# A change to a kernel

A Trainium2 kernel in raw Bass. Each change is traced through the code before it is run; then its result is given, and at the end why.

## The inputs

From the reference program:

~~~python
kernel_name = 'mk_decoder_postln_d2_seqx_r4_07c817'
~~~

The reference program's inputs, by name, type and shape:

~~~text
x: float32 [16, 256, 256]
ctx_1024: float32 [16, 256, 256]
L0_attn_wq: float32 [256, 64]
L0_attn_bq: float32 [64]
L0_attn_wqc: float32 [64, 128]
L0_attn_bqc: float32 [128]
L0_attn_wqr: float32 [256, 128]
L0_attn_bqr: float32 [128]
L0_attn_wkv: float32 [256, 64]
L0_attn_bkv: float32 [64]
L0_attn_wkr: float32 [256, 128]
L0_attn_bkr: float32 [128]
L0_attn_wkc: float32 [64, 128]
L0_attn_bkc: float32 [128]
L0_attn_wv: float32 [64, 256]
L0_attn_bv: float32 [256]
L0_attn_wo: float32 [256, 256]
L0_attn_bo: float32 [256]
L0_xattn_wq: float32 [256, 256]
L0_xattn_wk: float32 [256, 256]
L0_xattn_wv: float32 [256, 256]
L0_xattn_wo: float32 [256, 256]
L0_ffn_w_gate: float32 [1024, 256]
L0_ffn_w_up: float32 [1024, 256]
L0_ffn_w_down: float32 [256, 1024]
L1_attn_norm_scale: float32 [256]
L1_attn_in_w: float32 [512, 256]
L1_attn_in_b: float32 [512]
L1_attn_dw_w: float32 [256, 1, 3]
L1_attn_dw_b: float32 [256]
L1_attn_pw_w: float32 [256, 256]
L1_attn_pw_b: float32 [256]
L1_attn_f_win: float32 [64, 256]
L1_attn_f_wout: float32 [256, 64]
L1_attn_f_logA: float32 [64]
L1_attn_f_B: float32 [64]
L1_attn_f_C: float32 [64]
L1_attn_f_logdt: float32 []
L1_attn_b_win: float32 [64, 256]
L1_attn_b_wout: float32 [256, 64]
L1_attn_b_logA: float32 [64]
L1_attn_b_B: float32 [64]
L1_attn_b_C: float32 [64]
L1_attn_b_logdt: float32 []
L1_attn_out_w: float32 [256, 256]
L1_attn_out_b: float32 [256]
L1_xattn_W_q: float32 [256, 256]
L1_xattn_b_q: float32 [256]
L1_xattn_W_k: float32 [256, 256]
L1_xattn_b_k: float32 [256]
L1_xattn_W_v: float32 [256, 256]
L1_xattn_b_v: float32 [256]
L1_ffn_w1_w: float32 [1024, 256]
L1_ffn_w1_s: float32 [1024]
L1_ffn_w2_w: float32 [1024, 256]
L1_ffn_w2_s: float32 [1024]
L1_ffn_h1_w: float32 [1024, 1024]
L1_ffn_h1_s: float32 [1024]
L1_ffn_h2_w: float32 [1024, 1024]
L1_ffn_h2_s: float32 [1024]
L1_ffn_w3_w: float32 [256, 1024]
L1_ffn_w3_s: float32 [256]
~~~

## The kernel

This version passes the check below. Parts that the changes do not touch are left out, as marked.

~~~python
from contextlib import ExitStack
import numpy as np
import concourse.bass as bass
from concourse import mybir
P = 128
B, S, D = 16, 256, 256
TT = S // P
DT = D // P
H, HD = 16, 16
PAIRS = H // 2
SLOT = P // 2
QUAD = SLOT // HD
GROUPS, GH = 8, 2
CHAINS = 2
CB = 8 // CHAINS
STEPS = B // CHAINS
LATENT = 64
INNER = 1024
IT = INNER // P
STATES = 64
BANK = 512
# ... lines 22 to 29 left out
AX = mybir.AxisListType
def f32(ap):
    return ap.bitcast(F32)
def product(nc, out, left, right, start, stop, whole=None, **kw):
# ... lines 34 to 39 left out
        last = nc.tensor.matmul(out, l, r, start=start and n == 0, stop=stop and n == len(passes) - 1, **kw)
    return last
def halves(pair, *index):
    return pair[0][index], pair[1][index]
# ... lines 44 to 49 left out
def constants():
    ident = np.eye(P, dtype=np.float32)
# ... lines 52 to 59 left out
    for t in range(4):
        for e in range(2):
            for d in range(HD):
                row = 32 * t + HD * e + d
                for v, parts in enumerate(((0, 1), (2,), (0, 2), (1,))):
                    for part in parts:
                        stack[row, v, t, SLOT * e + HD * part + d] = 1.0
# ... lines 67 to 73 stand in the diff
def split_weights(nc, core, name, jobs, lo_used=None):
    with ExitStack() as mem:
        def sb(name_of, shape, dt=F32):
            return mem.enter_context(nc.sbuf_tensor(f"{name}_{name_of}", shape, dt))
        raw = [sb(f"raw{n}", hi.shape) for n, (_, hi, _) in enumerate(jobs)]
        units = [(n, c) for n, (_, hi, _) in enumerate(jobs) for c in range(hi.shape[1])]
        loaded = [core.semaphore(f"{name}_loaded{u}") for u in range(len(units))]
        hi_done, lo_done = core.semaphore(f"{name}_hi_done"), core.semaphore(f"{name}_lo_done")
        if lo_used is not None:
            found, ones, count = sb("found", [P, len(units)]), sb("ones", [P, 1]), sb("count", [1, 1])
            summed, found_ready, counted = (core.semaphore(f"{name}_{n}") for n in ("summed", "found_ready", "counted"))
        with nc.Block() as block:
            @block.sync
            def _(sp):
                for u, (n, c) in enumerate(units):
                    sp.dma_start(raw[n][:, c], jobs[n][0][:, c]).then_inc(loaded[u], 16)
            @block.scalar
            def _(act):
                def sum_lo(u):
                    n, c = units[u]
                    act.wait_ge(lo_done, u + 1)
                    nc.scalar.activation(raw[n][:, c], f32(jobs[n][2][:, c]), ACT.Abs, accum_out=found[:, u:u + 1]).then_inc(summed, 1)
                for u, (n, c) in enumerate(units):
                    act.wait_ge(loaded[u], 16)
                    nc.scalar.copy(jobs[n][1][:, c], raw[n][:, c]).then_inc(hi_done, 1)
# ... lines 99 to 103 left out
            def _(dve):
                for u, (n, c) in enumerate(units):
                    dve.wait_ge(hi_done, u + 1)
                    nc.vector.tensor_sub(jobs[n][2][:, c], raw[n][:, c], f32(jobs[n][1][:, c])).then_inc(lo_done, 1)
# ... lines 108 to 115 left out
            if lo_used is not None:
                @block.tensor
                def _(pe):
                    pe.wait_ge(found_ready, 1)
                    nc.tensor.matmul(core.ps[0:1, 0, 0:len(units)], ones[:], found[:], start=True, stop=True).then_inc(counted, 1)
# ... lines 121 to 126 left out
class Core:
    def semaphore(self, name):
        self.stage_semaphores.append(self.nc.alloc_semaphore(name=name))
        return self.stage_semaphores[-1]
# ... lines 131 to 139 left out
        last = nc.vector.bn_aggr(core.moments[:, t, :], core.stats[:, t, :])
# ... lines 141 to 147 left out
        last = nc.vector.tensor_scalar(outs[t], core.rows[:, t, :], core.moments[:, t, 0:1],
                                       core.rstd[:, t:t + 1], ALU.subtract, ALU.mult)
# ... lines 150 to 154 left out
def rstd_steps(nc, core, pool, mean_ready, rstd_ready, j, tiles, with_offset=False):
# ... lines 156 to 160 left out
    last = nc.gpsimd.tensor_tensor(core.rstd[:, 0:tiles], core.shifted[:, 0:tiles], core.minus_half[:, 0:tiles], ALU.pow)
    if with_offset:
        pool.drain()
        last = nc.gpsimd.tensor_tensor(core.offset[:, 0:tiles], core.minus_mean[:, 0:tiles], core.rstd[:, 0:tiles], ALU.mult)
    last.then_inc(rstd_ready, 1)
def tile_of(core, i, t):
    return core.X[:, i, t * D:(t + 1) * D]
def head_attention(nc, core, w, ctx_dram, first):
    tag = "latent" if first else "cross"
    ps, ident, ident16, masks = core.ps, core.ident, core.ident16, core.masks
    with ExitStack() as mem:
        def sb(name, shape, dt=F32):
            return mem.enter_context(nc.sbuf_tensor(f"{tag}_{name}", shape, dt))
        def sem(name):
            return core.semaphore(f"{tag}_{name}")
        def pair(name, shape):
            return sb(name + "_hi", shape, F32R), sb(name + "_lo", shape, F32R)
# ... lines 178 to 225 left out
            weights_in, hi_done = sem("weights_in"), sem("hi_done")
            with nc.Block() as block:
                @block.sync
                def _(sp):
                    for dst, src in loads:
                        sp.dma_start(dst, src).then_inc(weights_in, 16)
                @block.scalar
                def _(act):
                    act.wait_ge(weights_in, 16 * len(loads))
                    for hi, lo, src in splits:
                        nc.scalar.copy(hi, src).then_inc(hi_done, 1)
                    nc.scalar.copy(pick[:], raw_pick[:])
# ... lines 238 to 248 left out
        xT = chained(pair, "xT", [P, DT, S])
        qk = chained(pair, "qk", [P, 2, 2, S])
        stacked = chained(sb, "stacked", [P, PAIRS, 2, S], F32R)
        values = chained(sb, "values", [P, TT, H, P])
        part_max = chained(sb, "part_max", [P, GROUPS, 3 * GH])
        neg_max = chained(sb, "neg_max", [P, TT, H])
        max_parts = chained(sb, "max_parts", [P, TT, 2 * H], F32R)
        maxT = chained(sb, "maxT", [2 * H, S], F32R)
        probs = chained(sb, "probs", [P, 2, GH * (S + P)])
# ... lines 258 to 260 left out
        mixedT = [(hi[:, 0], lo[:, 0]) for hi, lo in qk]
# ... lines 262 to 271 left out
        ctx_in = [sem(f"ctx_in{e}") for e in range(CHAINS)]
        x_copied, x_biased, rows_added = sem("x_copied"), sem("x_biased"), sem("rows_added")
        xT_raw, xT_hi, xT_ready = sem("xT_raw"), sem("xT_hi"), sem("xT_ready")
        cT_hi, cT_ready = sem("cT_hi"), sem("cT_ready")
        latent_raw, latent_act, latent_ready = sem("latent_raw"), sem("latent_act"), sem("latent_ready")
        rope_raw, rope_biased, rope_done = sem("rope_raw"), sem("rope_biased"), sem("rope_done")
        content_raw, values_raw, values_ready = sem("content_raw"), sem("values_raw"), sem("values_ready")
        qk_act, k_act, qk_ready = sem("qk_act"), sem("k_act"), sem("qk_ready")
        stack_raw, stacked_in = sem("stack_raw"), sem("stacked_in")
        scored, max_taken = sem("scored"), sem("max_taken")
        max_split, maxT_raw, maxT_ready = sem("max_split"), sem("maxT_raw"), sem("maxT_ready")
        shifted, exped, weighed = sem("shifted"), sem("exped"), sem("weighed")
        normed, mixedT_hi, mixedT_ready = sem("normed"), sem("mixedT_hi"), sem("mixedT_ready")
        projected, mean_ready, rstd_ready = sem("projected"), sem("mean_ready"), sem("rstd_ready")
        ALL = slice(None)
        def bank(e, b, width=S):
            return ps[:, CB * e + b, :].rearrange("p (a s) -> p a s", s=width)
        XT_BANK, VAL_BANK, LAT_BANK, ROPE_BANK = 0, 1, 2, 3
# ... lines 290 to 301 left out
        with nc.Block() as block:
# ... lines 303 to 412 left out
                def query_scores(e, g, j):
                    if g >= 2:
                        pe.wait_ge(max_taken, nth(j, e, g - 2, GROUPS))
                    score_group(e, g, 2 * (g % 2), 0).then_inc(scored, 1)
                def turn_maxima(e, j):
                    pe.wait_ge(max_split, nth(j, e))
                    for t in range(TT):
                        last = nc.tensor.transpose(ps[0:2 * H, CB * e + MAXT_BANK, t * P:(t + 1) * P], f32(max_parts[e][:, t, :]), ident[:])
                    last.then_inc(maxT_raw, 1)
# ... lines 422 to 486 left out
                def split_context(e, j):
                    act.wait_ge(ctx_in[e], 16 * j + 16)
                    nc.scalar.copy(cT[e][0][:], c_in[e][:]).then_inc(cT_hi, 1)
# ... lines 490 to 503 left out
                def mixed_hi(e, c, j):
                    act.wait_ge(normed, nth(j, e, 2 * c + 1, H // QUAD))
                    nc.scalar.copy(mixedT[e][0][:, c], mixedT_f[e][:, c]).then_inc(mixedT_hi, 1)
# ... lines 507 to 568 left out
            def _(dve):
                def split_context(e, j):
                    dve.wait_ge(cT_hi, nth(j, e))
                    nc.vector.tensor_sub(cT[e][1][:], c_in[e][:], f32(cT[e][0][:])).then_inc(cT_ready, 1)
# ... lines 573 to 599 left out
                def mixed_lo(e, c, j):
                    dve.wait_ge(mixedT_hi, nth(j, e, c, DT))
                    nc.vector.tensor_sub(mixedT[e][1][:, c], mixedT_f[e][:, c], f32(mixedT[e][0][:, c])).then_inc(mixedT_ready, 1)
# ... lines 603 to 703 left out
                if first:
                    turn_by_rope(0, 0)
                    turn_by_rope(1, 0)
                for e in chains:
# ... lines 708 to 713 stand in the diff
    TILES = B * TT
    with ExitStack() as mem:
        def sb(name, shape, dt=F32):
            return mem.enter_context(nc.sbuf_tensor(f"quant_{name}", shape, dt))
        def sem(name):
            return core.semaphore(f"quant_{name}")
        gate_w, up_w, down_w = sb("gate_w", [P, DT, INNER], BF16), sb("up_w", [P, DT, INNER], BF16), sb("down_w", [P, IT, D], BF16)
        raw = sb("raw", [P, 6, INNER])
        flat = [t[:].rearrange("p c n -> p (c n)") for t in (gate_w, up_w, down_w)]
        sums, ones = sb("sums", [P, 6]), sb("ones", [P, P])
        w_sum, w_scale, w_out, inv_scale = (sb(n, [P, 3]) for n in ("w_sum", "w_scale", "w_out", "inv_scale"))
# ... lines 725 to 733 left out
        x_measured, x_rounded, x_turned, xT_ready, in_scaled = (sem(n) for n in ("x_measured", "x_rounded", "x_turned", "xT_ready", "in_scaled"))
        gate_raw, up_raw, gated, hidden_ready, h_measured, h_rounded = (sem(n) for n in ("gate_raw", "up_raw", "gated", "hidden_ready", "h_measured", "h_rounded"))
        h_turned, hT_ready, down_raw, row_added = (sem(n) for n in ("h_turned", "hT_ready", "down_raw", "row_added"))
        mean_ready, rstd_ready, normalized = (sem(n) for n in ("mean_ready", "rstd_ready", "normalized"))
# ... lines 738 to 742 left out
        with nc.Block() as block:
            @block.sync
            def _(sp):
                for u in range(6):
                    source = weights[u // 2].rearrange("p c n -> p (c n)")
                    sp.dma_start(raw[:, u, :], source[:, (u % 2) * INNER:(u % 2 + 1) * INNER]).then_inc(raw_in[u], 16)
            @block.tensor
            def _(pe):
                def turn_state(i):
# ... lines 752 to 811 left out
                def normalize(i, e):
                    act.wait_ge(rstd_ready, i + 1)
                    for t in range(TT):
                        n = TT * e + t
                        nc.scalar.activation(tile_of(core, i, t), core.rows[:, n, :], ACT.Identity, scale=core.rstd[:, n:n + 1], bias=core.offset[:, n:n + 1])
# ... lines 817 to 946 left out
    ps = core.ps
    RMS_EPS, SMALL_A = 1e-6, 1e-6
    with ExitStack() as mem:
        def sb(name, shape, dt=F32):
            return mem.enter_context(nc.sbuf_tensor(f"ssm_{name}", shape, dt))
        def sem(name):
            return core.semaphore(f"ssm_{name}")
        def pair(name, shape):
            return sb(name + "_hi", shape, F32R), sb(name + "_lo", shape, F32R)
# ... lines 956 to 969 left out
        normed = sb("normed", [P, CHAINS * TT, D])
        xT, conv_p, mixed, gated_p = (chained(pair, n, [P, DT, S]) for n in ("xT", "conv_p", "mixed", "gated_p"))
# ... lines 972 to 977 left out
        xT_raw, xT_hi, xT_ready, x_raw, z_raw, x_padded, gate_ready = (sem(n) for n in (
            "xT_raw", "xT_hi", "xT_ready", "x_raw", "z_raw", "x_padded", "gate_ready"))
# ... lines 980 to 982 left out
        gated_done, gated_hi, gated_ready, out_raw, rows_added, mean_ready, rstd_ready = (sem(n) for n in (
            "gated_done", "gated_hi", "gated_ready", "out_raw", "rows_added", "mean_ready", "rstd_ready"))
# ... lines 985 to 989 left out
        half = (slice(0, STATES), slice(STATES, P))
# ... lines 991 to 999 left out
            def _(sp):
                for dst, src in loads:
                    sp.dma_start(dst, src).then_inc(params_in, 16)
# ... lines 1003 to 1232 left out
    ps = core.ps
    scale = D ** -0.5
    with ExitStack() as mem:
        def sb(name, shape, dt=F32):
            return mem.enter_context(nc.sbuf_tensor(f"full_{name}", shape, dt))
        def sem(name):
            return core.semaphore(f"full_{name}")
        def pair(name, shape):
            return sb(name + "_hi", shape, F32R), sb(name + "_lo", shape, F32R)
        w_q, w_k, w_v = (pair(n, [P, DT, D]) for n in ("w_q", "w_k", "w_v"))
# ... lines 1243 to 1247 left out
        c_in = chained(sb, "c_in", [P, DT, S])
        xT, cT, q, k = (chained(pair, n, [P, DT, S]) for n in ("xT", "cT", "q", "k"))
        v_f, v = chained(sb, "v_f", [P, TT, D]), chained(pair, "v", [P, TT, D])
        neg_max, bias, sums, inv_sum = (chained(sb, n, [P, TT]) for n in ("neg_max", "bias", "sums", "inv_sum"))
        probs, probsT = chained(sb, "probs", [P, TT, S]), chained(pair, "probsT", [P, TT, S])
        biases_in, x_copied = sem("biases_in"), sem("x_copied")
        ctx_in = [sem(f"ctx_in{e}") for e in chains]
        xT_raw, xT_hi, xT_ready, cT_hi, cT_ready = (sem(n) for n in ("xT_raw", "xT_hi", "xT_ready", "cT_hi", "cT_ready"))
        q_raw, k_raw, v_raw, q_hi, k_hi, q_ready, k_ready, v_biased, v_hi, v_ready = (sem(n) for n in (
            "q_raw", "k_raw", "v_raw", "q_hi", "k_hi", "q_ready", "k_ready", "v_biased", "v_hi", "v_ready"))
        scored, bias_ready, exped, pT_raw, pT_hi, pT_ready, out_raw, rows_added, mean_ready, rstd_ready = (sem(n) for n in (
            "scored", "bias_ready", "exped", "pT_raw", "pT_hi", "pT_ready", "out_raw", "rows_added", "mean_ready", "rstd_ready"))
# ... lines 1260 to 1332 left out
                def split_context(j):
                    for e in chains:
                        act.wait_ge(ctx_in[e], 16 * j + 16)
                        nc.scalar.copy(cT[e][0][:], c_in[e][:]).then_inc(cT_hi, 1)
# ... lines 1337 to 1369 left out
            def _(pool):
                with pool.Fori(0, STEPS) as j:
                    rstd_steps(nc, core, pool, mean_ready, rstd_ready, j, CHAINS * TT)
                    pool.drain()
            @block.vector
            def _(dve):
                def split_context(j):
                    for e in chains:
                        dve.wait_ge(cT_hi, nth(j, e))
                        nc.vector.tensor_sub(cT[e][1][:], c_in[e][:], f32(cT[e][0][:])).then_inc(cT_ready, 1)
# ... lines 1380 to 1430 left out
def feed_forward(nc, core, w):
    ps = core.ps
    CH = 2 * S
    CHUNKS, CT = B * S // CH, CH // P
    LAST = CHUNKS - 1
    ALL = slice(None)
# ... lines 1437 to 1442 left out
        for tiles in ((0, 1), *((o,) for o in range(2, IT))):
# ... lines 1444 to 1453 left out
        def sb(name, shape, dt=F32):
            return mem.enter_context(nc.sbuf_tensor(f"ffn_a_{name}", shape, dt))
        def sem(name):
            return core.semaphore(f"ffn_a_{name}")
        def pair(name, shape):
            return sb(name + "_hi", shape, F32R), sb(name + "_lo", shape, F32R)
# ... lines 1460 to 1464 left out
        xT = pair("xT", [P, DT, CH])
# ... lines 1466 to 1468 left out
        scales_in, x_copied, x_turned, xT_hi, xT_ready = sem("scales_in"), sem("x_copied"), sem("x_turned"), sem("xT_hi"), sem("xT_ready")
# ... lines 1470 to 1580 left out
    with ExitStack() as mem:
        def sb(name, shape, dt=F32):
            return mem.enter_context(nc.sbuf_tensor(f"ffn_b_{name}", shape, dt))
        def sem(name):
            return core.semaphore(f"ffn_b_{name}")
        def pair(name, shape):
            return sb(name + "_hi", shape, F32R), sb(name + "_lo", shape, F32R)
# ... lines 1588 to 1599 left out
        down_raw, mean_ready, rstd_ready = (sem(n) for n in ("down_raw", "mean_ready", "rstd_ready"))
        H2_BANK, Y_BANK = 0, 4
        with nc.Block() as block:
# ... lines 1603 to 1655 left out
            def _(pool):
                with pool.Fori(0, CHUNKS) as j:
                    rstd_steps(nc, core, pool, mean_ready, rstd_ready, j, CT)
                    pool.drain()
            @block.vector
            def _(dve):
# ... lines 1662 to 1665 left out
                def chunk_steps(j, last_chunk):
# ... lines 1667 to 1674 left out
                    for b in range(CT // TT):
                        tiles = slice(TT * b, TT * (b + 1))
# ... lines 1677 to 1687 left out
def decoder(nc, a, out):
    with ExitStack() as sems, ExitStack() as mem:
        core = Core()
        core.nc, core.stage_semaphores = nc, []
        core.X = mem.enter_context(nc.sbuf_tensor("state", [P, B, TT * D], F32))
        core.ps = mem.enter_context(nc.psum_tensor("ps", [P, 8, BANK], F32))
        def small(name, shape, dt=F32):
            return mem.enter_context(nc.sbuf_tensor(name, shape, dt))
# ... lines 1696 to 1701 left out
        core.x_in = sems.enter_context(nc.semaphore("x_in"))
        core.X_IN = 16 * B
        const_in = sems.enter_context(nc.semaphore("const_in"))
        with nc.Block() as block:
            @block.sync
            def _(sp):
                sp.dma_start(core.ident[:], a["c_ident"]).then_inc(const_in, 16)
                sp.dma_start(core.mask_f[:, 0, :], a["c_mask"][0]).then_inc(const_in, 16)
                sp.dma_start(core.mask_f[:, 1, :], a["c_mask"][1]).then_inc(const_in, 16)
                for b in range(B):
                    sp.dma_start(core.X[:, b, :].rearrange("p (t d) -> p t d", d=D), a["x"][b].rearrange("(t p) d -> p t d", p=P)).then_inc(core.x_in, 16)
            @block.vector
            def _(dve):
                nc.vector.memset(core.eps[:], LN_EPS)
                nc.vector.memset(core.zeros[:], 0.0)
                nc.vector.memset(core.minus_half[:], -0.5)
                dve.wait_ge(const_in, 48)
                nc.vector.tensor_copy(core.ident16[:], core.ident[:])
                for n in range(2):
# ... lines 1721 to 1727 stand in the diff
        state_space(nc, core, {k[8:]: v for k, v in a.items() if k.startswith("L1_attn")})
        core.end_stage()
        full_attention(nc, core, {k[9:]: v for k, v in a.items() if k.startswith("L1_xattn")}, a["ctx_1024"])
        core.end_stage()
        feed_forward(nc, core, {k[7:]: v for k, v in a.items() if k.startswith("L1_ffn")})
        core.end_stage()
        out_done = sems.enter_context(nc.semaphore("out_done"))
        with nc.Block() as block:
            @block.sync
            def _(sp):
                for b in range(B):
                    sp.dma_start(out[b].rearrange("(t p) d -> p t d", p=P), core.X[:, b, :].rearrange("p (t d) -> p t d", d=D)).then_inc(out_done, 16)
                sp.wait_ge(out_done, 16 * B)
INPUTS = 'x ctx_1024 L0_attn_wq L0_attn_bq L0_attn_wqc L0_attn_bqc L0_attn_wqr L0_attn_bqr L0_attn_wkv L0_attn_bkv L0_attn_wkr L0_attn_bkr L0_attn_wkc L0_attn_bkc L0_attn_wv L0_attn_bv L0_attn_wo L0_attn_bo L0_xattn_wq L0_xattn_wk L0_xattn_wv L0_xattn_wo L0_ffn_w_gate L0_ffn_w_up L0_ffn_w_down L1_attn_norm_scale L1_attn_in_w L1_attn_in_b L1_attn_dw_w L1_attn_dw_b L1_attn_pw_w L1_attn_pw_b L1_attn_f_win L1_attn_f_wout L1_attn_f_logA L1_attn_f_B L1_attn_f_C L1_attn_f_logdt L1_attn_b_win L1_attn_b_wout L1_attn_b_logA L1_attn_b_B L1_attn_b_C L1_attn_b_logdt L1_attn_out_w L1_attn_out_b L1_xattn_W_q L1_xattn_b_q L1_xattn_W_k L1_xattn_b_k L1_xattn_W_v L1_xattn_b_v L1_ffn_w1_w L1_ffn_w1_s L1_ffn_w2_w L1_ffn_w2_s L1_ffn_h1_w L1_ffn_h1_s L1_ffn_h2_w L1_ffn_h2_s L1_ffn_w3_w L1_ffn_w3_s'.split()
TURNED = """L0_xattn_wq L0_xattn_wk L0_xattn_wv L0_xattn_wo L0_ffn_w_gate L0_ffn_w_up L0_ffn_w_down
L1_attn_in_w L1_attn_pw_w L1_attn_f_win L1_attn_b_win L1_attn_out_w L1_xattn_W_q L1_xattn_W_k L1_xattn_W_v
# ... lines 1744 to 1751 stand in the diff
        return value.T.reshape(-1, P, value.shape[0]).transpose(1, 0, 2)
    if name in COLUMNS:
        return value.reshape(-1, P).T
    if name == "L1_attn_dw_w":
        return value.reshape(DT, P, -1).transpose(1, 0, 2)
# ... lines 1757 to 1761 left out
def kernel(**inputs):
# ... lines 1763 to 1766 left out
    for name, value in [(n, inputs[n]) for n in INPUTS] + list(constants().items()):
        value = np.ascontiguousarray(laid_out(name, value))
# ... lines 1769 to 1773 left out
~~~

## The check

Each version is built for the chip and then run in the instruction-level simulator with its race detector on. The run must end, and the outputs must be finite and agree with the reference within bounds. A version can fail by a data race, a semaphore race, a deadlock, NaN or inf, wrong values, a read of memory that it has not written, or a refusal by the build. The simulator fills memory that was never written with NaN and refuses most reads of bytes that still belong to an earlier tile.

## Change 1, to the kernel above

~~~diff
--- before.py
+++ after.py
@@ -67,7 +67,12 @@
     pick = np.zeros((2 * H, H, P), np.float32)
     for h in range(H):
         pick[h, h] = pick[H + h, h] = 1.0
+    ones = np.zeros((2, 2, 8, PAIRS, 2, S), np.float32)
+    for p in range(PAIRS):
+        for a in range(2):
+            ones[p // 4, :, 2 * (p % 4) + a, p, a] = 1.0
     return {
+        "c_ones": ones.reshape(2 * H, PAIRS, 2, S),
         "c_ident": ident, "c_mask": mask, "c_rope": rope.astype(np.float32),
         "c_stack": stack.reshape(P, 16 * P), "c_pick": pick.reshape(2 * H, H * P),
     }
@@ -708,6 +713,482 @@
                     values_projected(e, 0)
                     heads_lo(e, 0)
                 over_pairs(dve, pair_steps)
+def piped_attention(nc, core, w, ctx_dram):
+    ps, ident, ident16, masks = core.ps, core.ident, core.ident16, core.masks
+    scale = HD ** -0.5
+    QUADS = H // 4
+    HALF = PAIRS // 2
+    ROWS = 3 * HD
+    with ExitStack() as mem:
+        def sb(name, shape, dt=F32):
+            return mem.enter_context(nc.sbuf_tensor(f"cross_{name}", shape, dt))
+        def sem(name):
+            return core.semaphore(f"cross_{name}")
+        def pair(name, shape):
+            return sb(name + "_hi", shape, F32R), sb(name + "_lo", shape, F32R)
+        w_q, w_k, w_v, w_out = (pair(n, [P, DT, D]) for n in ("w_q", "w_k", "w_v", "w_out"))
+        queries = [sb(f"queries{n}", [P, PAIRS, S], F32R) for n in range(3)]
+        keys = [sb(f"keys{n}", [P, PAIRS, 2, S], F32R) for n in range(3)]
+        values = [sb(f"values{n}", [P, TT, H, 2 * HD]) for n in range(3)]
+        split_in = nc.dram_tensor("cross_split", [2, 2, 2, 2, P, S], F32, kind="Internal").ap()
+        ones_rows = nc.dram_tensor("cross_ones", [2 * H, PAIRS, 2, S], F32, kind="Internal").ap()
+        weights_in, hi_done, ones_staged, ones_in, cleared = (sem(n) for n in ("weights_in", "hi_done", "ones_staged", "ones_in", "cleared"))
+        with ExitStack() as staging:
+            jobs = []
+            for name, part in (("wq", w_q), ("wk", w_k), ("wv", w_v), ("wo", w_out)):
+                raw = staging.enter_context(nc.sbuf_tensor(f"cross_raw_{name}", [P, DT, D], F32))
+                jobs.append((w[name], raw, part))
+            with nc.Block() as block:
+                @block.sync
+                def _(sp):
+                    for src, raw, _ in jobs:
+                        sp.dma_start(raw[:], src).then_inc(weights_in, 16)
+                    sp.dma_start(ones_rows, w["c_ones"]).then_inc(ones_staged, 16)
+                    sp.wait_ge(ones_staged, 16)
+                    sp.wait_ge(cleared, 6)
+                    for n in range(3):
+                        sp.dma_start(f32(keys[n][2 * ROWS:P].rearrange("p a b s -> p (a b s)")), ones_rows.rearrange("p a b s -> p (a b s)")).then_inc(ones_in, 16)
+                    sp.wait_ge(ones_in, 48)
+                @block.scalar
+                def _(act):
+                    act.wait_ge(weights_in, 16 * len(jobs))
+                    for _, raw, (hi, _) in jobs:
+                        nc.scalar.copy(hi[:], raw[:]).then_inc(hi_done, 1)
+                @block.vector
+                def _(dve):
+                    for n in range(3):
+                        nc.vector.memset(f32(queries[n][:]), 0.0).then_inc(cleared, 1)
+                    nc.vector.memset(f32(keys[0][:]), 0.0).then_inc(cleared, 1)
+                    dve.wait_ge(weights_in, 16 * len(jobs))
+                    for n, (_, raw, (hi, lo)) in enumerate(jobs):
+                        dve.wait_ge(hi_done, n + 1)
+                        nc.vector.tensor_sub(lo[:], raw[:], f32(hi[:]))
+                @block.gpsimd
+                def _(pool):
+                    for n in (1, 2):
+                        nc.gpsimd.memset(f32(keys[n][:]), 0.0).then_inc(cleared, 1)
+                    for n in range(3):
+                        nc.gpsimd.memset(values[n][:], 1.0)
+        xT, cT, qk, mixedT = pair("xT", [P, DT, S]), pair("cT", [P, DT, S]), pair("qk", [P, 2, 2, S]), pair("mixedT", [P, DT, S])
+        probs = sb("probs", [P, 2, 3, BANK])
+        neg_max = sb("neg_max", [P, 2, TT, 8])
+        max_parts = sb("max_parts", [P, 2, TT, 2, 8], F32R)
+        maxT = sb("maxT", [2 * 8, 2, S], F32R)
+        mixed, inv_sum = sb("mixed", [P, TT, H, HD]), sb("inv_sum", [P, TT, H])
+        mixed_raw = core.x_plus
+        c_in = [core.x_now[:, TT * n:TT * (n + 1), :] for n in range(2)]
+        ctx_in = [sem(f"ctx_in{n}") for n in range(2)]
+        written = [sem(f"written{n}") for n in range(2)]
+        stacked_in = [sem(f"stacked_in{n}") for n in range(2)]
+        max_in = [sem(f"max_in{n}") for n in range(2)]
+        xT_raw, xT_hi, xT_ready, cT_ready = sem("xT_raw"), sem("xT_hi"), sem("xT_ready"), sem("cT_ready")
+        q_raw, q_hi, k_raw, k_hi, qk_ready = sem("q_raw"), sem("q_hi"), sem("k_raw"), sem("k_hi"), sem("qk_ready")
+        values_raw, values_ready = sem("values_raw"), sem("values_ready")
+        scored, max_taken, max_split, turned, ring_used = sem("scored"), sem("max_taken"), sem("max_split"), sem("turned"), sem("ring_used")
+        shifted, weighed, evacuated = sem("shifted"), sem("weighed"), sem("evacuated")
+        out_turned, normed, mixedT_raw, mixedT_hi, mixedT_ready = sem("out_turned"), sem("normed"), sem("mixedT_raw"), sem("mixedT_hi"), sem("mixedT_ready")
+        projected, rows_added, mean_ready, rstd_ready = sem("projected"), sem("rows_added"), sem("mean_ready"), sem("rstd_ready")
+        ALL = slice(None)
+        FIRST_RING, SECOND_RING, OUT_BANK, M0, M1 = 0, 2, 4, 6, 7
+        SLOTS = range(-3, B + 2)
+        def live(i):
+            return 0 <= i < B
+        ring = {}
+        for s in SLOTS:
+            for g in range(QUADS):
+                for step in ("A", "turn", "B", "C"):
+                    if step == "turn":
+                        i, half = (s, 1) if g == 0 else (s + 1, 0)
+                        if g in (0, 2) and live(i):
+                            ring["turn", i, half] = len(ring)
+                    elif live(s):
+                        ring[step, s, g] = len(ring)
+        def halved(b):
+            return ps[:, b, :].rearrange("p (a s) -> p a s", s=S)
+        def quarters(b):
+            return ps[:, b, :].rearrange("p (a s) -> p a s", s=P)
+        with nc.Block() as block:
+            @block.sync
+            def _(sp):
+                def load_context(i):
+                    if i >= 2:
+                        sp.wait_ge(cT_ready, i - 1)
+                    sp.dma_start(c_in[i % 2], ctx_dram[i]).then_inc(ctx_in[i % 2], 16)
+                def write_parts(i):
+                    sp.wait_ge(qk_ready, 2 * i + 2)
+                    for n in range(2):
+                        sp.dma_start(split_in[i % 2, :, :, n].rearrange("k a p s -> p (k a) s"), f32(qk[n][:].rearrange("p k a s -> p (k a) s"))).then_inc(written[i % 2], 16)
+                def read_parts(i):
+                    sp.wait_ge(written[i % 2], 32 * (i // 2) + 32)
+                    if i >= 3:
+                        sp.wait_ge(shifted, 12 * (i - 2))
+                    for a in range(2):
+                        base = ROWS * a
+                        both = [split_in[i % 2, k, a].rearrange("n (d q) s -> (n d) q s", d=HD) for k in range(2)]
+                        for dst, src in ((queries[i % 3][base:base + 2 * HD], both[0]), (queries[i % 3][base + 2 * HD:base + ROWS], both[0][0:HD]),
+                                         (keys[i % 3][base:base + HD, :, a, :], both[1][0:HD]), (keys[i % 3][base + HD:base + ROWS, :, a, :], both[1])):
+                            sp.dma_start(f32(dst), src).then_inc(stacked_in[i % 2], 16)
+                def spread_maxima(i, half):
+                    sp.wait_ge(ring_used, ring["turn", i, half] + 1)
+                    first = 2 * ROWS + 2 * 8 * half
+                    dst = queries[i % 3][first:first + 2 * 8, HALF * half:HALF * (half + 1), :]
+                    sp.dma_start(f32(dst), f32(maxT[:, half:half + 1, :]).to_broadcast([2 * 8, HALF, S])).then_inc(max_in[half], 16)
+                load_context(0)
+                load_context(1)
+                for s in SLOTS:
+                    if live(s + 2):
+                        write_parts(s + 2)
+                    if live(s):
+                        spread_maxima(s, 1)
+                    if live(s + 2):
+                        read_parts(s + 2)
+                    if 2 <= s + 4 < B:
+                        load_context(s + 4)
+                    if live(s + 1):
+                        spread_maxima(s + 1, 0)
+            @block.tensor
+            def _(pe):
+                def query_scores(i, g, step):
+                    n = 12 * i + 3 * g + "ABC".index(step)
+                    if n >= 2:
+                        pe.wait_ge(max_taken, n - 1)
+                    if g == 0 and step == "A":
+                        pe.wait_ge(stacked_in[i % 2], 128 * (i // 2) + 128)
+                    b = FIRST_RING + n % 2
+                    q, k = queries[i % 3], keys[i % 3]
+                    if step == "C":
+                        nc.tensor.matmul(quarters(b), ident16[:], masks[:, 0], start=True, stop=False, skip_group_check=True)
+                        for a in range(2):
+                            p = 2 * g + a
+                            last = nc.tensor.matmul(quarters(b)[:, 2 * a:2 * a + 2, :], q[0:2 * ROWS, p, 0:P], k[0:2 * ROWS, p, :, 0:P], start=False, stop=True, skip_group_check=True)
+                    else:
+                        p = 2 * g + "AB".index(step)
+                        nc.tensor.matmul(halved(b)[:, :, P:S], ident16[:], masks[:, 0, 0:2], start=True, stop=False, skip_group_check=True)
+                        last = nc.tensor.matmul(halved(b), q[0:2 * ROWS, p, P:S], k[0:2 * ROWS, p], start=False, stop=True, skip_group_check=True)
+                    last.then_inc(scored, 1)
+                def key_scores(i, g, step):
+                    n = ring[step, i, g]
+                    if n >= 2:
+                        pe.wait_ge(ring_used, n - 1)
+                    if step == "A" and g in (0, 2):
+                        pe.wait_ge(max_in[g // 2], 16 * i + 16)
+                    b = SECOND_RING + n % 2
+                    q, k = queries[i % 3], keys[i % 3]
+                    if step == "C":
+                        nc.tensor.matmul(quarters(b), ident16[:], masks[:, 1], start=True, stop=False, skip_group_check=True)
+                        for m in range(4):
+                            p, a = 2 * g + m // 2, m % 2
+                            last = nc.tensor.matmul(quarters(b)[:, m, :], k[:, p, a, P:S], q[:, p, P:S], start=False, stop=True, skip_group_check=True)
+                    else:
+                        p = 2 * g + "AB".index(step)
+                        nc.tensor.matmul(halved(b)[:, :, 0:P], ident16[:], masks[:, 1, 0:2], start=True, stop=False, skip_group_check=True)
+                        for a in range(2):
+                            last = nc.tensor.matmul(halved(b)[:, a, :], k[:, p, a, 0:P], q[:, p, :], start=False, stop=True, skip_group_check=True)
+                    last.then_inc(shifted, 1)
+                def turn_maxima(i, half):
+                    n = ring["turn", i, half]
+                    if n >= 2:
+                        pe.wait_ge(ring_used, n - 1)
+                    pe.wait_ge(max_split, 2 * i + half + 1)
+                    for t in range(TT):
+                        last = nc.tensor.transpose(ps[0:2 * 8, SECOND_RING + n % 2, t * P:(t + 1) * P], f32(max_parts[:, half, t].rearrange("p n h -> p (n h)")), ident[:])
+                    last.then_inc(turned, 1)
+                def weigh(i, g):
+                    q = QUADS * i + g
+                    pe.wait_ge(ring_used, ring["C", i, g] + 1)
+                    if g == 0:
+                        pe.wait_ge(values_ready, i + 1)
+                    if q >= 2:
+                        pe.wait_ge(evacuated, q - 1)
+                    for kt in range(TT):
+                        for m in range(4):
+                            out = ps[2 * HD * m:2 * HD * (m + 1), OUT_BANK + q % 2, 0:S]
+                            v = values[i % 3][:, kt, 4 * g + m, :]
+                            if kt == 0:
+                                nc.tensor.matmul(out, v, probs[:, q % 2, m // 2, S * (m % 2):S * (m % 2 + 1)], start=True, stop=False, skip_group_check=True)
+                            else:
+                                last = nc.tensor.matmul(out[:, P:S], v, probs[:, q % 2, 2, P * m:P * (m + 1)], start=False, stop=True, skip_group_check=True)
+                    last.then_inc(weighed, 1)
+                def turn_state(i):
+                    if i >= 1:
+                        pe.wait_ge(values_ready, i)
+                    for c in range(DT):
+                        for t in range(TT):
+                            last = nc.tensor.transpose(halved(M1)[:, c, t * P:(t + 1) * P], core.X[:, i, t * D + c * P:t * D + (c + 1) * P], ident[:])
+                    last.then_inc(xT_raw, 1)
+                def project_queries(i):
+                    pe.wait_ge(xT_ready, i + 1)
+                    for m in range(2):
+                        for c in range(DT):
+                            last = product(nc, halved(M1)[:, m, :], halves(w_q, ALL, c, slice(m * P, (m + 1) * P)), halves(xT, ALL, c), c == 0, c == DT - 1)
+                    last.then_inc(q_raw, 1)
+                def project_keys(i):
+                    pe.wait_ge(cT_ready, i + 1)
+                    pe.wait_ge(qk_ready, 2 * i + 1)
+                    for m in range(2):
+                        for c in range(DT):
+                            last = product(nc, halved(M1)[:, m, :], halves(w_k, ALL, c, slice(m * P, (m + 1) * P)), halves(cT, ALL, c), c == 0, c == DT - 1)
+                    last.then_inc(k_raw, 1)
+                def project_values(i):
+                    pe.wait_ge(qk_ready, 2 * min(i + 2, B))
+                    for t in range(TT):
+                        for c in range(DT):
+                            last = product(nc, halved(M1)[:, t, :], halves(cT, ALL, c, slice(t * P, (t + 1) * P)), halves(w_v, ALL, c), c == 0, c == DT - 1)
+                    last.then_inc(values_raw, 1)
+                def turn_out(i, t):
+                    if t == 0:
+                        pe.wait_ge(evacuated, QUADS * i + QUADS)
+                        if i >= 1:
+                            pe.wait_ge(rows_added, i)
+                    else:
+                        pe.wait_ge(normed, TT * i + t)
+                    for g in range(QUADS):
+                        last = nc.tensor.transpose(quarters(M0)[:, g, :], mixed_raw[:, g, t * P:(t + 1) * P], ident[:])
+                    last.then_inc(out_turned, 1)
+                def turn_mixed(i):
+                    pe.wait_ge(normed, TT * i + TT)
+                    for c in range(DT):
+                        for t in range(TT):
+                            last = nc.tensor.transpose(halved(M0)[:, c, t * P:(t + 1) * P], mixed[:, t].rearrange("p h d -> p (h d)")[:, c * P:(c + 1) * P], ident[:])
+                    last.then_inc(mixedT_raw, 1)
+                def project_mixed(i):
+                    pe.wait_ge(mixedT_ready, i + 1)
+                    for t in range(TT):
+                        for c in range(DT):
+                            last = product(nc, halved(M0)[:, t, :], halves(mixedT, ALL, c, slice(t * P, (t + 1) * P)), halves(w_out, ALL, c), c == 0, c == DT - 1)
+                    last.then_inc(projected, 1)
+                def scores(s, g, step):
+                    if live(s + 1):
+                        query_scores(s + 1, g, step)
+                    if live(s):
+                        key_scores(s, g, step)
+                for s in SLOTS:
+                    scores(s, 0, "A")
+                    if live(s):
+                        turn_maxima(s, 1)
+                    if live(s - 2):
+                        project_mixed(s - 2)
+                    scores(s, 0, "B")
+                    if live(s + 2):
+                        project_values(s + 2)
+                    scores(s, 0, "C")
+                    if live(s - 1):
+                        weigh(s - 1, 3)
+                    scores(s, 1, "A")
+                    if live(s + 3):
+                        turn_state(s + 3)
+                    scores(s, 1, "B")
+                    if live(s - 1):
+                        turn_out(s - 1, 0)
+                    scores(s, 1, "C")
+                    if live(s):
+                        weigh(s, 0)
+                    scores(s, 2, "A")
+                    if live(s + 1):
+                        turn_maxima(s + 1, 0)
+                    if live(s - 1):
+                        turn_out(s - 1, 1)
+                    scores(s, 2, "B")
+                    if live(s + 3):
+                        project_queries(s + 3)
+                    scores(s, 2, "C")
+                    if live(s):
+                        weigh(s, 1)
+                    scores(s, 3, "A")
+                    if live(s - 1):
+                        turn_mixed(s - 1)
+                    scores(s, 3, "B")
+                    if live(s + 3):
+                        project_keys(s + 3)
+                    scores(s, 3, "C")
+                    if live(s):
+                        weigh(s, 2)
+            @block.scalar
+            def _(act):
+                def exponentials(i, g, step):
+                    q = QUADS * i + g
+                    act.wait_ge(shifted, 12 * i + 3 * g + "ABC".index(step) + 1)
+                    if step == "A" and q >= 2:
+                        act.wait_ge(weighed, q - 1)
+                    nc.scalar.activation(probs[:, q % 2, "ABC".index(step), :], ps[:, SECOND_RING + ring[step, i, g] % 2, :], ACT.Exp, scale=scale).then_inc(ring_used, 1)
+                def copy_maxima(i, half):
+                    act.wait_ge(turned, 2 * i + half + 1)
+                    if i >= 1:
+                        act.wait_ge(max_in[half], 16 * i)
+                    nc.scalar.copy(maxT[:, half, :], ps[0:2 * 8, SECOND_RING + ring["turn", i, half] % 2, 0:S]).then_inc(ring_used, 1)
+                def evacuate(i, g):
+                    q = QUADS * i + g
+                    act.wait_ge(weighed, q + 1)
+                    if i >= 1:
+                        act.wait_ge(out_turned, TT * i)
+                    nc.scalar.copy(mixed_raw[:, g, :], ps[:, OUT_BANK + q % 2, 0:S]).then_inc(evacuated, 1)
+                def state_hi(i):
+                    act.wait_ge(xT_raw, i + 1)
+                    nc.scalar.copy(xT[0][:], halved(M1)).then_inc(xT_hi, 1)
+                def projected_hi(i, n, raw, done):
+                    act.wait_ge(raw, i + 1)
+                    if i >= 1:
+                        act.wait_ge(written[(i - 1) % 2], 32 * ((i - 1) // 2) + 32)
+                    nc.scalar.copy(qk[0][:, n], halved(M1)).then_inc(done, 1)
+                def mixed_hi(i):
+                    act.wait_ge(mixedT_raw, i + 1)
+                    nc.scalar.copy(mixedT[0][:], halved(M0)).then_inc(mixedT_hi, 1)
+                def normalize(i):
+                    act.wait_ge(rstd_ready, i + 1)
+                    for t in range(TT):
+                        n = TT * (i % 2) + t
+                        nc.scalar.activation(tile_of(core, i, t), core.rows[:, n, :], ACT.Identity, scale=core.rstd[:, n:n + 1], bias=core.offset[:, n:n + 1])
+                for s in SLOTS:
+                    if live(s):
+                        exponentials(s, 0, "A")
+                        copy_maxima(s, 1)
+                        exponentials(s, 0, "B")
+                    if live(s - 1):
+                        evacuate(s - 1, 2)
+                    if live(s):
+                        exponentials(s, 0, "C")
+                        exponentials(s, 1, "A")
+                    if live(s - 1):
+                        evacuate(s - 1, 3)
+                    if live(s + 3):
+                        state_hi(s + 3)
+                    if live(s):
+                        exponentials(s, 1, "B")
+                        exponentials(s, 1, "C")
+                        exponentials(s, 2, "A")
+                    if live(s + 1):
+                        copy_maxima(s + 1, 0)
+                    if live(s):
+                        exponentials(s, 2, "B")
+                        evacuate(s, 0)
+                    if live(s + 3):
+                        projected_hi(s + 3, 0, q_raw, q_hi)
+                    if live(s):
+                        exponentials(s, 2, "C")
+                        exponentials(s, 3, "A")
+                        evacuate(s, 1)
+                    if live(s - 1):
+                        mixed_hi(s - 1)
+                    if live(s):
+                        exponentials(s, 3, "B")
+                    if live(s + 3):
+                        projected_hi(s + 3, 1, k_raw, k_hi)
+                    if live(s):
+                        exponentials(s, 3, "C")
+                    if live(s - 2):
+                        normalize(s - 2)
+            @block.gpsimd
+            def _(pool):
+                def split_context(i):
+                    pool.wait_ge(ctx_in[i % 2], 16 * (i // 2) + 16)
+                    if i >= 1:
+                        pool.wait_ge(values_raw, i)
+                    source = c_in[i % 2]
+                    nc.gpsimd.tensor_copy(cT[0][:], source)
+                    pool.drain()
+                    nc.gpsimd.tensor_tensor(cT[1][:], source, f32(cT[0][:]), ALU.subtract).then_inc(cT_ready, 1)
+                def row_statistics(i):
+                    tiles = slice(TT * (i % 2), TT * (i % 2 + 1))
+                    pool.wait_ge(mean_ready, i + 1)
+                    nc.gpsimd.tensor_tensor(core.shifted[:, tiles], core.moments[:, tiles, 1], core.eps[:, tiles], ALU.add)
+                    nc.gpsimd.tensor_tensor(core.minus_mean[:, tiles], core.zeros[:, tiles], core.moments[:, tiles, 0], ALU.subtract)
+                    pool.drain()
+                    nc.gpsimd.tensor_tensor(core.rstd[:, tiles], core.shifted[:, tiles], core.minus_half[:, tiles], ALU.pow)
+                    pool.drain()
+                    nc.gpsimd.tensor_tensor(core.offset[:, tiles], core.minus_mean[:, tiles], core.rstd[:, tiles], ALU.mult).then_inc(rstd_ready, 1)
+                for s in SLOTS:
+                    if live(s - 2):
+                        row_statistics(s - 2)
+                    if live(s + 3):
+                        split_context(s + 3)
+            @block.vector
+            def _(dve):
+                def maxima(i, g, step):
+                    n = 12 * i + 3 * g + "ABC".index(step)
+                    dve.wait_ge(scored, n + 1)
+                    half, first = g // 2, 4 * (g % 2)
+                    if step == "C":
+                        out, scores = neg_max[:, half, 0, first:first + 4], quarters(FIRST_RING + n % 2)
+                    else:
+                        first += 2 * "AB".index(step)
+                        out, scores = neg_max[:, half, 1, first:first + 2], halved(FIRST_RING + n % 2)
+                    nc.vector.tensor_reduce(out, scores, AX.X, ALU.max, negate=True).then_inc(max_taken, 1)
+                def split_maxima(i, half):
+                    dve.drain()
+                    if i >= 1:
+                        dve.wait_ge(turned, 2 * i + half - 1)
+                    nc.vector.tensor_copy(max_parts[:, half, :, 0], neg_max[:, half])
+                    dve.drain()
+                    nc.vector.tensor_sub(max_parts[:, half, :, 1], neg_max[:, half], f32(max_parts[:, half, :, 0])).then_inc(max_split, 1)
+                def state_lo(i):
+                    dve.wait_ge(xT_hi, i + 1)
+                    nc.vector.tensor_sub(xT[1][:], halved(M1), f32(xT[0][:])).then_inc(xT_ready, 1)
+                def projected_lo(i, n, done):
+                    dve.wait_ge(done, i + 1)
+                    nc.vector.tensor_sub(qk[1][:, n], halved(M1), f32(qk[0][:, n])).then_inc(qk_ready, 1)
+                def copy_values(i):
+                    dve.wait_ge(values_raw, i + 1)
+                    nc.vector.tensor_copy(values[i % 3][:, :, :, 0:HD], halved(M1).rearrange("p t (h d) -> p t h d", d=HD)).then_inc(values_ready, 1)
+                def normalize_out(i, t):
+                    dve.wait_ge(out_turned, TT * i + t + 1)
+                    out = ps[:, M0, :].rearrange("p (h d) -> p h d", d=2 * HD)
+                    nc.vector.reciprocal(inv_sum[:, t], out[:, :, HD])
+                    dve.drain()
+                    nc.vector.tensor_mul(mixed[:, t], out[:, :, 0:HD], inv_sum[:, t].unsqueeze(2).to_broadcast([P, H, HD])).then_inc(normed, 1)
+                def mixed_lo(i):
+                    dve.wait_ge(mixedT_hi, i + 1)
+                    nc.vector.tensor_sub(mixedT[1][:], halved(M0), f32(mixedT[0][:])).then_inc(mixedT_ready, 1)
+                def add_rows(i):
+                    tiles = slice(TT * (i % 2), TT * (i % 2 + 1))
+                    dve.wait_ge(projected, i + 1)
+                    nc.vector.tensor_add(core.rows[:, tiles], halved(M0), core.X[:, i, :].rearrange("p (t d) -> p t d", d=D)).then_inc(rows_added, 1)
+                    dve.drain()
+                    for n in range(TT * (i % 2), TT * (i % 2 + 1)):
+                        nc.vector.bn_stats(core.stats[:, n, :], core.rows[:, n, :])
+                    dve.drain()
+                    for n in range(TT * (i % 2), TT * (i % 2 + 1)):
+                        last = nc.vector.bn_aggr(core.moments[:, n, :], core.stats[:, n, :])
+                    last.then_inc(mean_ready, 1)
+                for s in SLOTS:
+                    if live(s + 1):
+                        maxima(s + 1, 0, "A")
+                    if live(s - 2):
+                        add_rows(s - 2)
+                    if live(s + 1):
+                        maxima(s + 1, 0, "B")
+                    if live(s + 2):
+                        copy_values(s + 2)
+                    if live(s + 1):
+                        maxima(s + 1, 0, "C")
+                        maxima(s + 1, 1, "A")
+                    if live(s + 3):
+                        state_lo(s + 3)
+                    if live(s + 1):
+                        maxima(s + 1, 1, "B")
+                    if live(s - 1):
+                        normalize_out(s - 1, 0)
+                    if live(s + 1):
+                        maxima(s + 1, 1, "C")
+                        split_maxima(s + 1, 0)
+                        maxima(s + 1, 2, "A")
+                    if live(s - 1):
+                        normalize_out(s - 1, 1)
+                    if live(s + 1):
+                        maxima(s + 1, 2, "B")
+                    if live(s + 3):
+                        projected_lo(s + 3, 0, q_hi)
+                    if live(s + 1):
+                        maxima(s + 1, 2, "C")
+                        maxima(s + 1, 3, "A")
+                    if live(s - 1):
+                        mixed_lo(s - 1)
+                    if live(s + 1):
+                        maxima(s + 1, 3, "B")
+                    if live(s + 3):
+                        projected_lo(s + 3, 1, k_hi)
+                    if live(s + 1):
+                        maxima(s + 1, 3, "C")
+                        split_maxima(s + 1, 1)
 def quantized_feed_forward(nc, core, w_gate, w_up, w_down):
     ps = core.ps
     weights = (w_gate, w_up, w_down)
@@ -1721,7 +2202,7 @@
                     nc.vector.tensor_copy(core.masks[:, n], core.mask_f[:, n:n + 1, :].to_broadcast([P, 4, P]))
         head_attention(nc, core, {k[8:]: v for k, v in a.items() if k.startswith("L0_attn")} | {k: v for k, v in a.items() if k.startswith("c_")}, None, True)
         core.end_stage()
-        head_attention(nc, core, {k[9:]: v for k, v in a.items() if k.startswith("L0_xattn")} | {k: v for k, v in a.items() if k.startswith("c_")}, a["ctx_1024"], False)
+        piped_attention(nc, core, {k[9:]: v for k, v in a.items() if k.startswith("L0_xattn")} | {k: v for k, v in a.items() if k.startswith("c_")}, a["ctx_1024"])
         core.end_stage()
         quantized_feed_forward(nc, core, a["L0_ffn_w_gate"], a["L0_ffn_w_up"], a["L0_ffn_w_down"])
         core.end_stage()
@@ -1744,8 +2225,16 @@
 L1_ffn_w1_w L1_ffn_w2_w L1_ffn_h1_w L1_ffn_h2_w L1_ffn_w3_w""".split()
 COLUMNS = """L1_attn_norm_scale L1_attn_in_b L1_attn_dw_b L1_attn_pw_b L1_xattn_b_q L1_xattn_b_k
 L1_ffn_w1_s L1_ffn_w2_s L1_ffn_h1_s L1_ffn_h2_s""".split()
+SPREAD = np.array([(8 * c + h) * HD + d for c in range(2) for d in range(HD) for h in range(8)])
+GROUPED = np.array([(8 * (n % 2) + 2 * g + n // 2) * HD + d for g in range(4) for n in range(4) for d in range(HD)])
 def laid_out(name, value):
     value = np.asarray(value)
+    if name in ("L0_xattn_wq", "L0_xattn_wk"):
+        value = value[SPREAD]
+    if name == "L0_xattn_wv":
+        value = value[GROUPED]
+    if name == "L0_xattn_wo":
+        value = value[:, GROUPED]
     if name == "ctx_1024":
         return value.transpose(0, 2, 1).reshape(B, DT, P, S).transpose(0, 2, 1, 3)
     if name in TURNED:
~~~

### Trace

1. Hunks in order.
   - `constants()` gains `ones` and a new input `c_ones`, `[32, 8, 2, 256]`.
   - `piped_attention` is added. It has new SBUF tensors, DRAM `cross_split` and `cross_ones`, and semaphores prefixed `cross_`. Banks 0-1 are the first ring, 2-3 the second ring, 4-5 the output, 6 `M0`, 7 `M1`. It runs `SLOTS = range(-3, B + 2)`, that is -3 to 17.
   - `decoder` calls it in place of the second `head_attention`.
   - `laid_out` permutes `wq`, `wk`, `wv`, `wo` of `L0_xattn` by `SPREAD` and `GROUPED`.

2. `c_ones`: axes `(2, 2, 8, 8, 2, 256)` reshape to 32 rows. For p=0, a=0 the rows c=0, both hi/lo, head 0 are one; for p=7, a=1 they are c=1, head 7. `spread_maxima(i, half)` writes query rows `96 + 16*half` to +16, for pairs `4*half` to +4. Row order hi 0-7, lo 0-7 matches `max_parts` `[.., 2, 8]`. The layouts agree.

3. Staging block. `cleared` receives 3+1 from the vector engine and 2 from gpsimd, total 6, matched by `sp.wait_ge(cleared, 6)`. The ones go into `keys[n][96:128]` after that. Do the ones overlap a still-running memset? No: all six increments are completions of all six memsets. `weights_in` is 4 x 16 = 64 and both readers wait for 64. The vector subtraction n waits for `hi_done` n+1. These close.

4. Space, per partition: state 32 KiB, weights 16, queries 3 x 8 = 24, keys 3 x 16 = 48, values 3 x 4 = 12, the four pairs 4+4+8+4 = 20, probs 12, maxT and mixed 4, small ones under 1. About 169 KiB plus the shared small tensors, whose declarations are partly left out. The Trainium skill's SBUF page gives about 208 KiB usable, so nothing printed exceeds it.

5. Operands. `weigh` writes 32 partitions at 0, 32, 64, 96, legal start partitions. GpSimd touches only SBUF (`c_in`, `cT`, `moments`, `values`), never `ps`. `tensor_sub(xT[1][:], halved(M1), f32(xT[0][:]))` has one PSUM input. Widths per matmul are at most 512 columns, one bank. Nothing here is illegal on the printed lines.

6. Bank `M1` chain for state i. `turn_state(i)` increments `xT_raw`; `state_hi` reads and increments `xT_hi`; `state_lo` waits `xT_hi` and increments `xT_ready`; `project_queries` waits `xT_ready` i+1. Then `q_raw`, `projected_hi`, `q_hi`, `projected_lo`, giving `qk_ready` = 2i+1. `project_keys` waits 2i+1 and the same path gives 2i+2. ACT and DVE reads and PE writes of bank 7 are each separated by a wait. No PSUM collision appears.

7. First slot, s = -3. PE: `live(s+3)` holds for state 0, so `turn_state(0)`, `project_queries(0)`, `project_keys(0)` are issued; everything else is dead, since `project_values(s+2)` would be state -1. Pool: `split_context(0)` waits `ctx_in[0]` 16 (from `load_context(0)`) and raises `cT_ready` to 1, so `project_keys(0)` passes. After the slot `qk_ready` = 2.

8. Slot s = -2 on PE, in program order:
   - `scores(-2, 0, "A")`: `live(-1)` and `live(-2)` false, nothing.
   - `scores(-2, 0, "B")`: nothing.
   - `if live(s + 2): project_values(s + 2)` gives `project_values(0)`, which begins with `pe.wait_ge(qk_ready, 2 * min(i + 2, B))`: with i=0, B=16, the value is 4.
   - only afterwards `turn_state(1)`, `project_queries(1)`, `project_keys(1)`.

   Does anything else raise `qk_ready` to 4? The only incrementing line is `nc.vector.tensor_sub(qk[1][:, n], ...).then_inc(qk_ready, 1)` in `projected_lo`. Its calls are `projected_lo(s + 3, 0, q_hi)` and `projected_lo(s + 3, 1, k_hi)`: two per state. Counts 3 and 4 belong to state 1.

9. Can DVE produce counts 3 and 4 without PE? `projected_lo(1, 0, q_hi)` waits `q_hi` >= 2. `q_hi` comes from `projected_hi(1, 0, q_raw, q_hi)` on ACT, which waits `q_raw` >= 2. `q_raw` comes from `project_queries(1)`, behind the blocked wait on the same PE queue. A wait stalls its engine's stream, and the reorder window in the Trainium skill's TensorE page only pulls LDWEIGHTS ahead; matmuls stay in program order. PE therefore stands at 4 with `qk_ready` at 2.

10. The other queues at that point. DVE in slot -2 calls `copy_values(0)`, waiting `values_raw` 1, raised only by `project_values(0)`. ACT waits in `state_hi(1)` for `xT_raw` 2. Pool's `split_context(1)` waits `values_raw` 1. SP gets through `write_parts(0)` (`qk_ready` 2 is met), `read_parts(0)` (8 DMAs, 128) and `load_context(2)` (`cT_ready` 1 met), then in slot -1 waits in `write_parts(1)` for `qk_ready` 4. All five wait on PE.

11. Middle and last trips of the same wait. At s = 5, `project_values(7)` asks for 18, while states 0-7 give 16. At s = 13, `project_values(15)` asks for 2*min(17,16) = 32, and states 0-15 give 32, so the `min` makes only the last state satisfiable. The formula fits an order where the next state's projections come before the values, but the printed PE order issues them after.

12. Could another fault come before? Up to slot -2 the accesses include bank 7 (ordered in step 6), `qk` halves (each written once), `cross_split` written then read behind `written[0]` 32, and query/key rows written once in disjoint ranges after the staging block. No earlier race, NaN or foreign read shows in these lines.

13. Weighing. The stop at `project_values(0)` is certain on every schedule, since one queue waits for an increment that its own later instructions must cause. Nothing printed comes ahead of it. The forecast is a hang in the second attention stage of layer 0, with PE waiting for `qk_ready` 4 and the semaphore at 2.

Verdict before the run: it deadlocks (chance of passing: 3 in 100).

### Result

The version deadlocked.

~~~text
DeadlockException: Deadlock detected!
simulate(): machine quiescent with 54 timeline(s) still parked — deadlock:
  core 0 I-2215: parked on SemWait { wait: SyncWait { sync_type: semaphore, id: 123, ant_name: Some("cross_qk_ready"), wait_mode: sem_ge_imm, wait_value: Some(4), wait_reg: None }, receive_overhead_ns: 0 }
  core 0 I-2531: parked on SemWait { wait: SyncWait { sync_type: semaphore, id: 123, ant_name: Some("cross_qk_ready"), wait_mode: sem_ge_imm, wait_value: Some(4), wait_reg: None }, receive_overhead_ns: 29 }
~~~

## Trying a fix

Steps 8 and 9 found it: `cross_qk_ready` parks on 4, while `project_values(0)` precedes state 1's projections. It needs `2 * i + 2`, its own keys' evacuation. That releases `copy_values(i)` before `weigh(i - 3, 3)` reads the same `values[i % 3]`, so the copy needs a `weighed` wait.

~~~diff
--- before.py
+++ after.py
@@ -931,5 +931,5 @@
                     last.then_inc(k_raw, 1)
                 def project_values(i):
-                    pe.wait_ge(qk_ready, 2 * min(i + 2, B))
+                    pe.wait_ge(qk_ready, 2 * i + 2)
                     for t in range(TT):
                         for c in range(DT):
@@ -1128,4 +1128,6 @@
                     nc.vector.tensor_sub(qk[1][:, n], halved(M1), f32(qk[0][:, n])).then_inc(qk_ready, 1)
                 def copy_values(i):
+                    if i >= 3:
+                        dve.wait_ge(weighed, QUADS * (i - 2))
                     dve.wait_ge(values_raw, i + 1)
                     nc.vector.tensor_copy(values[i % 3][:, :, :, 0:HD], halved(M1).rearrange("p t (h d) -> p t h d", d=HD)).then_inc(values_ready, 1)
~~~

Count 2i+2 comes from the preceding slot and still protects bank `M1` from the values product. The added wait asks for 4(i-2), the completion of `weigh(i - 3, 3)`. Before that weighing PE needs only maxima A and B of the next state, which DVE has already issued, so no cycle appears. The remaining risk is a fault in the long pipeline that the first stop hid, or one in left-out lines. Chance of passing: 82 in 100.

The patched version passed the check.

The run confirms that `qk_ready` 2i+2 and the `weighed` wait together pass; the patched version was not run on a chip. No run tested the second hunk alone. The patch cures both faults. The overlap of `copy_values(i)` with `weigh(i - 3, 3)` that the added wait rules out was the hazard itself; issuing that weighing before `project_values(i)` is another place to mend. The forecast's "needs only maxima A and B" is false: the scores before it need A, and it also waits for ACT's `ring_used` and `evacuated`.

## Why change 1 failed

The rule comes from the code: a queue cannot pass a wait that only its own later instructions can satisfy. The Trainium skill's TensorE page keeps matmuls in order, so a chip would hang too. Nothing protected these lines before the change, which added `piped_attention` whole.

The values buffer has a second rule: a write to a rotating slot must be ordered after the last read of its former content. `values_raw` covers only what PE issued up to `project_values(i)`, and `weigh(i - 3, 3)` comes later.

The trace in hindsight. The forecast before the first run was right, by the real cause. Steps 8 and 9 decided it.

Step 10's "All five wait on PE" holds if PE is counted: the step lists four queues, DVE, ACT, Pool and SP, and PE, the fifth, waits on its own later instructions.

The trace missed a second hazard, which the deadlock hid and no run showed by itself. `weigh(s - 1, 3)` reads `values[(s - 1) % 3]`, the slot that `copy_values(s + 2)` writes. At s = 1 that is `weigh(0, 3)` against state 3, both in `values[0]`. Step 12 looked only up to slot -2, where the reuse of a `values` slot cannot appear. In the patched version `copy_values(3)` waits for `weighed` 4, the completion of `weigh(0, 3)`.

Step 4 rested partly on left-out declarations. The runs settle the space: the failing version was built and reached the simulator, and the patched version allocates the same tensors.

To carry over. In a hand-pipelined kernel, compare the value of each wait with the increments that can come without any later instruction of the same queue, directly or through other queues, starting with the first trip. For a rotating buffer, check also that its last read, if it is a compute read, comes, on the same in-order queue, before the compute step whose completion releases the overwrite, or that the overwrite waits for that read's completion, directly or through other queues.
